# Reordering the tensor engine's work: second tile's key and query products started early, and the expert output transpose moved two steps behind

A Trainium2 kernel in raw Bass, reviewed for correctness before it was run.

## The reference

~~~python
import numpy as np
import jax
import jax.numpy as jnp
def _softmax(x, axis=-1):
    return jax.nn.softmax(x, axis=axis)
def _gelu(x):
    return jax.nn.gelu(x, approximate=True)
def _silu(x):
    return jax.nn.silu(x)
def _sigmoid(x):
    return jax.nn.sigmoid(x)
def _layernorm(x, axis=-1, eps=1e-05):
    m = jnp.mean(x, axis=axis, keepdims=True)
    v = jnp.var(x, axis=axis, keepdims=True)
    return (x - m) / jnp.sqrt(v + eps)
def _scatter_add(tgt, idx, src, axis=0):
    return tgt.at[idx].add(src)
def _segment_sum(src, seg, n):
    return jax.ops.segment_sum(src, seg, n)
kernel_name = 'mk_xattn_ffn_d1_seqx_r8_f02107'
def setup_inputs(seed: int=0):
    np.random.seed(seed)
    _w = jnp.asarray
    def _rec_inputs():
        import jax
        import jax.numpy as jnp
        _rk = jax.random.key(seed)
        x = 0.0001212 + 1 * jax.random.normal(jax.random.fold_in(_rk, 1), (128, 64, 128), jnp.float32)
        _lenS = 64 - jax.random.randint(jax.random.fold_in(_rk, 7), (128,), 0, max(1, 64 // 4) + 1, jnp.int32)
        _lenS2 = 64 - jax.random.randint(jax.random.fold_in(_rk, 8), (128,), 0, max(1, 64 // 4) + 1, jnp.int32)
        _ctx_1024P = jax.random.normal(jax.random.fold_in(_rk, 11), (128, 16, 128), jnp.float32)
        _ctx_1024c = jax.random.dirichlet(jax.random.fold_in(_rk, 511), 0.3 * jnp.ones((16,), jnp.float32), (128, 64))
        _ctx_1024t = jnp.einsum('bsk,bkd->bsd', _ctx_1024c, _ctx_1024P)
        _ctx_1024t = _ctx_1024t * jax.lax.rsqrt(jnp.mean(jnp.square(_ctx_1024t)) + 1e-12) * 0.953939
        ctx_1024 = -0.000125008 + 0.999885 * (_ctx_1024t + 0.3 * jax.random.normal(jax.random.fold_in(_rk, 611), (128, 64, 128), jnp.float32))
        return (x, ctx_1024)
    x, ctx_1024 = _rec_inputs()
    def _L0_xattn_setup():
        import jax, jax.numpy as jnp
        import numpy as np
        B, L, D_MODEL, N_HEADS = (4, 1024, 128, 16)
        D_DEPTH = D_MODEL // N_HEADS
        def _split_heads(x):
            b, l, _ = x.shape
            return x.reshape(b, l, N_HEADS, D_DEPTH).transpose(0, 2, 1, 3)
        def _combine_heads(x):
            b, _, l, _ = x.shape
            return x.transpose(0, 2, 1, 3).reshape(b, l, D_MODEL)
        key = jax.random.key(seed)
        ks = jax.random.split(key, 8)
        s = 1.0 / np.sqrt(D_MODEL)
        return {'v': jax.random.normal(ks[0], (B, L, D_MODEL), dtype=jnp.float32), 'k': jax.random.normal(ks[1], (B, L, D_MODEL), dtype=jnp.float32), 'q': jax.random.normal(ks[2], (B, L, D_MODEL), dtype=jnp.float32), 'wq_w': jax.random.normal(ks[3], (D_MODEL, D_MODEL), dtype=jnp.float32) * s, 'wq_b': jnp.zeros((D_MODEL,), jnp.float32), 'wk_w': jax.random.normal(ks[4], (D_MODEL, D_MODEL), dtype=jnp.float32) * s, 'wk_b': jnp.zeros((D_MODEL,), jnp.float32), 'wv_w': jax.random.normal(ks[5], (D_MODEL, D_MODEL), dtype=jnp.float32) * s, 'wv_b': jnp.zeros((D_MODEL,), jnp.float32), 'wc_w': jax.random.normal(ks[6], (D_MODEL, D_MODEL), dtype=jnp.float32) * s, 'wc_b': jnp.zeros((D_MODEL,), jnp.float32)}
    _L0_xattn_all = _L0_xattn_setup()
    _L0_xattn_in = {k: v for k, v in _L0_xattn_all.items() if k in ('wq_w', 'wq_b', 'wk_w', 'wk_b', 'wv_w', 'wv_b', 'wc_w', 'wc_b')}
    del _L0_xattn_all
    def _L0_ffn_setup():
        import jax, jax.numpy as jnp
        import numpy as np
        D, H, O, E, TOPK = (128, 512, 128, 8, 2)
        B, S = (4, 128)
        key = jax.random.key(seed)
        ks = jax.random.split(key, 12)
        std = 0.02
        return {'hidden_states': jax.random.normal(ks[0], (B, S, D), dtype=jnp.float32), 'norm_weight': jnp.ones((D,), dtype=jnp.float32), 'router_w': jax.random.normal(ks[1], (E, D), dtype=jnp.float32) * std, 'sw1': jax.random.normal(ks[2], (D, H), dtype=jnp.float32) * (1.0 / np.sqrt(D)), 'sb1': jnp.zeros((H,), dtype=jnp.float32), 'sw2': jax.random.normal(ks[3], (H, O), dtype=jnp.float32) * (1.0 / np.sqrt(H)), 'sb2': jnp.zeros((O,), dtype=jnp.float32), 'ew1': jax.random.normal(ks[4], (E, D, H), dtype=jnp.float32) * (1.0 / np.sqrt(D)), 'eb1': jnp.zeros((E, H), dtype=jnp.float32), 'ew2': jax.random.normal(ks[5], (E, H, O), dtype=jnp.float32) * (1.0 / np.sqrt(H)), 'eb2': jnp.zeros((E, O), dtype=jnp.float32)}
    _L0_ffn_all = _L0_ffn_setup()
    _L0_ffn_in = {k: v for k, v in _L0_ffn_all.items() if k in ('norm_weight', 'router_w', 'sw1', 'sb1', 'sw2', 'sb2', 'ew1', 'eb1', 'ew2', 'eb2')}
    del _L0_ffn_all
    return {'x': x, 'ctx_1024': ctx_1024, 'L0_xattn_wq_w': _L0_xattn_in['wq_w'], 'L0_xattn_wq_b': _L0_xattn_in['wq_b'], 'L0_xattn_wk_w': _L0_xattn_in['wk_w'], 'L0_xattn_wk_b': _L0_xattn_in['wk_b'], 'L0_xattn_wv_w': _L0_xattn_in['wv_w'], 'L0_xattn_wv_b': _L0_xattn_in['wv_b'], 'L0_xattn_wc_w': _L0_xattn_in['wc_w'], 'L0_xattn_wc_b': _L0_xattn_in['wc_b'], 'L0_ffn_norm_weight': _L0_ffn_in['norm_weight'], 'L0_ffn_router_w': _L0_ffn_in['router_w'], 'L0_ffn_sw1': _L0_ffn_in['sw1'], 'L0_ffn_sb1': _L0_ffn_in['sb1'], 'L0_ffn_sw2': _L0_ffn_in['sw2'], 'L0_ffn_sb2': _L0_ffn_in['sb2'], 'L0_ffn_ew1': _L0_ffn_in['ew1'], 'L0_ffn_eb1': _L0_ffn_in['eb1'], 'L0_ffn_ew2': _L0_ffn_in['ew2'], 'L0_ffn_eb2': _L0_ffn_in['eb2']}
def reference(x, ctx_1024, L0_xattn_wq_w, L0_xattn_wq_b, L0_xattn_wk_w, L0_xattn_wk_b, L0_xattn_wv_w, L0_xattn_wv_b, L0_xattn_wc_w, L0_xattn_wc_b, L0_ffn_norm_weight, L0_ffn_router_w, L0_ffn_sw1, L0_ffn_sb1, L0_ffn_sw2, L0_ffn_sb2, L0_ffn_ew1, L0_ffn_eb1, L0_ffn_ew2, L0_ffn_eb2):
    import jax
    import jax.numpy as jnp
    def _L0_xattn_ref(v, k, q, wq_w, wq_b, wk_w, wk_b, wv_w, wv_b, wc_w, wc_b):
        import jax, jax.numpy as jnp
        import numpy as np
        B, L, D_MODEL, N_HEADS = (4, 1024, 128, 16)
        D_DEPTH = D_MODEL // N_HEADS
        def _split_heads(x):
            b, l, _ = x.shape
            return x.reshape(b, l, N_HEADS, D_DEPTH).transpose(0, 2, 1, 3)
        def _combine_heads(x):
            b, _, l, _ = x.shape
            return x.transpose(0, 2, 1, 3).reshape(b, l, D_MODEL)
        q_heads = jax.nn.elu(_split_heads(q @ wq_w + wq_b)) + 1.0
        k_heads = jax.nn.elu(_split_heads(k @ wk_w + wk_b)) + 1.0
        v_heads = _split_heads(v @ wv_w + wv_b)
        k_cumsum = jnp.cumsum(k_heads, axis=1)
        attn_free = q_heads * (k_heads / k_cumsum) * v_heads
        return _combine_heads(attn_free) @ wc_w + wc_b
    def _L0_ffn_ref(hidden_states, norm_weight, router_w, sw1, sb1, sw2, sb2, ew1, eb1, ew2, eb2):
        import jax, jax.numpy as jnp
        import numpy as np
        D, H, O, E, TOPK = (128, 512, 128, 8, 2)
        B, S = (4, 128)
        b, s, d = hidden_states.shape
        var = jnp.mean(jnp.square(hidden_states), axis=-1, keepdims=True)
        normed = hidden_states * jax.lax.rsqrt(var + 1e-08) * norm_weight
        shared = jnp.maximum(normed @ sw1 + sb1, 0.0) @ sw2 + sb2
        flat = normed.reshape(-1, d)
        T = flat.shape[0]
        probs = jax.nn.sigmoid(flat @ router_w.T)
        scores, idx = jax.lax.top_k(probs, TOPK)
        w = scores / (jnp.sum(scores, axis=-1, keepdims=True) + 1e-06)
        comb = jnp.zeros((T, E), dtype=flat.dtype)
        comb = comb.at[jnp.arange(T)[:, None], idx].add(w)
        h = jnp.maximum(jnp.einsum('td,edh->teh', flat, ew1) + eb1[None, :, :], 0.0)
        eo = jnp.einsum('teh,eho->teo', h, ew2) + eb2[None, :, :]
        routed = jnp.einsum('teo,te->to', eo, comb)
        return shared + routed.reshape(b, s, -1)
    x = x + _L0_xattn_ref(ctx_1024, ctx_1024, _layernorm(x, axis=-1), L0_xattn_wq_w, L0_xattn_wq_b, L0_xattn_wk_w, L0_xattn_wk_b, L0_xattn_wv_w, L0_xattn_wv_b, L0_xattn_wc_w, L0_xattn_wc_b)
    x = x + _L0_ffn_ref(_layernorm(x, axis=-1), L0_ffn_norm_weight, L0_ffn_router_w, L0_ffn_sw1, L0_ffn_sb1, L0_ffn_sw2, L0_ffn_sb2, L0_ffn_ew1, L0_ffn_eb1, L0_ffn_ew2, L0_ffn_eb2)
    return x
_drawn_inputs = setup_inputs
def setup_inputs(seed=0):
    import zlib
    import numpy as np
    out = dict(_drawn_inputs(seed))
    spreads = {'L0_xattn_wq_b': (0.0, 0.1),
     'L0_xattn_wk_b': (0.0, 0.1),
     'L0_xattn_wv_b': (0.0, 0.1),
     'L0_xattn_wc_b': (0.0, 0.1),
     'L0_ffn_norm_weight': (1.0, 0.2),
     'L0_ffn_sb1': (0.0, 0.1),
     'L0_ffn_sb2': (0.0, 0.1),
     'L0_ffn_eb1': (0.0, 0.1),
     'L0_ffn_eb2': (0.0, 0.1)}
    factors = {}
    for name, (base, spread) in spreads.items():
        noise = np.random.default_rng([zlib.crc32(name.encode()), seed]).standard_normal(out[name].shape)
        drawn = base * np.exp(spread * noise) if base else spread * noise
        out[name] = jnp.asarray(drawn.astype(out[name].dtype))
    for name, factor in factors.items():
        out[name] = (out[name] * factor).astype(out[name].dtype)
    return out
~~~

## The kernel before

This version passed the check below.

Parts that the change does not touch are left out, as marked.

~~~python
from contextlib import ExitStack
import numpy as np
import concourse.bass as bass
from concourse import mybir
F32 = mybir.dt.float32
F32R = mybir.dt.float32r
BF16 = mybir.dt.bfloat16
I32 = mybir.dt.int32
U32 = mybir.dt.uint32
ALU = mybir.AluOpType
ACT = mybir.ActivationFunctionType
AX = mybir.AxisListType.X
P = 128
D = 128
HID = 512
HC = HID // P
E = 8
TOPK = 2
HEADS, DEPTH = 16, 8
TOKENS = 128 * 64
SUB = 4
TILE = P * SUB
TILES = TOKENS // TILE
LN_EPS = 1e-5
RMS_EPS = 1e-8
COMB_EPS = 1e-6
SIG_ONE, SIG_ZERO = 16.635532, -88.0
COL_W, COL_ID, ROW = D, D + E, 140
REGION = TOKENS + TILE
PAD_ROW = E * REGION
X_ROWS = PAD_ROW + TILE
XTILES = TOPK * TOKENS // TILE + E - 1
OUT_ROWS = TOKENS + TILE
COL_B1, COL_B2, COL_HOT, EXTRA = 0, HC, HC + 1, HC + 1 + E
CM_IDENT, CM_BEFORE, CM_ONES, CM_HEADS = 0, P, 2 * P, 3 * P
CS_BASE, CS_EXPERT, CS_ID = 4 * P, 4 * P + SUB * E, 4 * P + SUB * E + E
CS_WHOLE = CS_ID + SUB
CS_SIGN = CS_WHOLE + 1
CONSTS = CS_SIGN + 1
TB_STEP, TB_UPTO, TB_TILE, TB_REG = 0, E * TILES, E * TILES + E * E, E * TILES + E * E + XTILES
TABLES = TB_REG + E
V_BQ, V_BK, V_BV, V_NW, V_SB1 = 0, 1, 2, 3, 4
VECS = V_SB1 + HC
def constants():
# ... lines 45 to 51 left out
    c[:, CS_BASE:CS_BASE + SUB * E] = np.tile(np.arange(E) * REGION, SUB)
# ... lines 53 to 57 left out
    t[0, TB_STEP:TB_UPTO] = np.tile(np.arange(TILES) * TILE, E)
# ... lines 59 to 62 left out
class Tile:
    def __init__(self, group, offset, period=2, tiles=TILES):
# ... lines 65 to 68 left out
        self.n = group * period + offset
    def later(self, k):
        return Tile(self.group, self.offset + k, self.period, self.tiles)
    def at_least(self, k):
        return not self.static or self.n >= k
    def exists(self):
        return not self.static or 0 <= self.n < self.tiles
def token_kernel(nc, x, ctx_in, wq, wk, wv, wc, vecs, bias_rows, router, sw1, sw2, ew1, ew2, extra, consts, tables,
                 rows_dram, out):
    with ExitStack() as stack:
        def sb(name, shape, dt=F32):
            return stack.enter_context(nc.sbuf_tensor("sb_" + name, shape, dt))
        def bank(name):
            return stack.enter_context(nc.psum_tensor("ps_" + name, [P, TILE], F32))
        def sem(name):
            return stack.enter_context(nc.semaphore(name))
# ... lines 85 to 106 left out
        HI, LO = 0, 1
# ... lines 108 to 133 left out
        DEEP = 3
# ... lines 135 to 149 left out
        w2b = [sb(f"w2b{k}", [P, HC, D]) for k in range(DEEP)]
        exb = [sb(f"exb{k}", [P, EXTRA]) for k in range(DEEP)]
        yb = [m[:].rearrange("p (s d) -> p s d", s=SUB) for m in (k_exp, k_lin, q_exp)]
        tok = [sb(f"tok{k}", [P, SUB], I32) for k in range(DEEP)]
        w_pick, w_row = sb("w_pick", [P, SUB, E]), [sb(f"w_row{k}", [P, SUB]) for k in range(DEEP)]
        xs = [[sb(f"xs{part}{k}", [P, TILE], F32R) for part in "hl"] for k in range(DEEP)]
        w1s = [[sb(f"w1{part}{k}", [P, HID], F32R) for part in "hl"] for k in range(DEEP)]
        w2s = [[sb(f"w2{part}{k}", [P, HC, D], F32R) for part in "hl"] for k in range(DEEP)]
        hs = [[sb(f"h{part}{k}", [P, HC, TILE], F32R) for part in "hl"] for k in range(DEEP)]
        b = [bank(f"b{k}") for k in range(8)]
        ps_ctxT, ps_xT, ps_k, ps_v, ps_q, ps_csum = b[0], b[1], b[2], b[3], b[4], b[6]
        ps_proj, ps_nT, ps_y = b[6], b[5], b[4]
        ps_h = [b[5], b[0], b[1], b[2]]
        ps_logit, ps_rank = b[7][:, 0:SUB * E], b[7][:, 64:64 + SUB * E]
        ps_count = b[6][:, 0:2 * E]
        pb_xT, pb_h, pb_yT, pb_y = b[0], b[1:5], b[5], b[6]
        ident, heads = cst[:, CM_IDENT:CM_IDENT + P], cst[:, CM_HEADS:CM_HEADS + P]
        base = cst[:, CS_BASE:CS_BASE + SUB * E].rearrange("p (s e) -> p s e", s=SUB)
        expert_no = cst[:, CS_EXPERT:CS_EXPERT + E]
        id0 = cst[:, CS_ID:CS_ID + SUB]
        consts_in = sem("consts_in")
        attention_in, ffn_in = sem("attention_in"), sem("ffn_in")
        ATTENTION_IN, FFN_IN = 16 * 6, 16 * 4
        x_in, c_in = pair_of(sem, "x_in"), pair_of(sem, "c_in")
        setup = sem("setup")
        ctxT_ps, xT_ps, k_ps, v_ps, q_ps = (sem(n) for n in ("ctxT_ps", "xT_ps", "k_ps", "v_ps", "q_ps"))
        csum_ps, proj_ps = sem("csum_ps"), sem("proj_ps")
        bias_steps, bias_sb = sem("bias_steps"), sem("bias_sb")
        rank_ps, nT_ps, logit_ps = sem("rank_ps"), sem("nT_ps"), sem("logit_ps")
        h_ps, y_ps, count_ps = sem("h_ps"), sem("y_ps"), sem("count_ps")
        ctxT_sb, k_parts, q_parts = sem("ctxT_sb"), sem("k_parts"), sem("q_parts")
        xn_sb, rows_sb, e_sb = sem("xn_sb"), sem("rows_sb"), sem("e_sb")
        h_sb = sem("h_sb")
        xnT_sb, kT_sb, qT_sb = sem("xnT_sb"), sem("kT_sb"), sem("qT_sb")
        nT_sb, n_hi, n_lo = sem("nT_sb"), sem("n_hi"), sem("n_lo")
        ws1_hi, ws1_lo = sem("ws1_hi"), sem("ws1_lo")
        inv_sb, qk_sb, qkn_sb, attn_sb = sem("inv_sb"), sem("qk_sb"), sem("qkn_sb"), sem("attn_sb")
        place_sb, placed_sb, slot_f_sb, slot_sb = (sem(n) for n in ("place_sb", "placed_sb", "slot_f_sb", "slot_sb"))
        key_sb, routed, out_ready, x2_sb = sem("key_sb"), sem("routed"), sem("out_ready"), sem("x2_sb")
        counted, seen_sb = sem("counted"), sem("seen_sb")
        route = sem("route")
        ROUTE_STEPS, CHOSEN = 9, 6
# ... lines 192 to 197 left out
        SCATTERS = TOPK * SUB
# ... lines 199 to 205 left out
        exb_in = [sem(f"exb_in{k}") for k in range(DEEP)]
        bxT_ps, bh_ps, byT_ps, by_ps = sem("bxT_ps"), sem("bh_ps"), sem("byT_ps"), sem("by_ps")
        xs_hi, xs_lo = sem("xs_hi"), sem("xs_lo")
        w1_hi, w1_lo, w2_hi, w2_lo = sem("w1_hi"), sem("w1_lo"), sem("w2_hi"), sem("w2_lo")
        h_hi, h_lo = sem("h_hi"), sem("h_lo")
        byT_sb, by_sb = sem("byT_sb"), sem("by_sb")
        pick_sb, w_sb = sem("pick_sb"), sem("w_sb")
        added = sem("added")
        ADDED = 16 * SUB
# ... lines 215 to 217 left out
        FIRST = Tile(0, 0)
        SCAT_ALL = 16 * SCATTERS * TILES // 2
        def pipeline(engine, step):
# ... lines 221 to 225 left out
            for t in range(TILES - 2, TILES + 2):
                step(Tile(0, t))
        def experts(engine, step, drain):
            for k in range(2 * DEEP):
                step(Tile(0, k, DEEP, XTILES))
# ... lines 231 to 236 left out
        XFIRST = Tile(0, 0, DEEP, XTILES)
        def carry_wait_dve():
            nc.vector.memset(carried[:, 1:2], 0.0)
        def carry_wait_pool(earlier):
            if not isinstance(earlier, int) or earlier > 0:
                nc.gpsimd.wait_ge(pool_carried, earlier)
            nc.gpsimd.tensor_tensor(carried[:, 0:1], minus_half[:, 0:1], minus_half[:, 0:1], ALU.mult
# ... lines 244 to 246 left out
        def _(sp):
            def load(t):
                if not t.exists():
                    return
                src = x_t[bass.ds(t.n, 1)].rearrange("a p n -> (a p) n")
                src_c = c_t[bass.ds(t.n, 1)].rearrange("a p n -> (a p) n")
                if t.at_least(2):
                    sp.wait_ge(x2_sb, t.n - 1)
                    sp.wait_ge(ctxT_ps, t.n - 1)
                sp.dma_start(x_sb[t.par][:], src).then_inc(x_in[t.par], 16)
                sp.dma_start(c_sb[t.par][:], src_c).then_inc(c_in[t.par], 16)
            def store(t):
                if not t.exists():
                    return
                sp.wait_ge(out_ready, t.n + 1)
                sp.dma_start(out_t[bass.ds(t.n, 1)].rearrange("a p n -> (a p) n"),
                             out_sb[t.par][:]).then_inc(stored[t.par], 16)
            sp.dma_start(x_sb[0][:], x_t[0]).then_inc(x_in[0], 16)
            sp.dma_start(cst[:], consts).then_inc(consts_in, 16)
            sp.dma_start(c_sb[0][:], c_t[0]).then_inc(c_in[0], 16)
            for dst, src in ((w_k, wk), (vec, vecs), (w_q, wq), (w_v, wv), (w_c, wc)):
                sp.dma_start(dst[:], src).then_inc(attention_in, 16)
            sp.dma_start(bias_in[:], bias_rows.rearrange("p (m n) -> p m n", m=2)).then_inc(attention_in, 16)
            sp.dma_start(x_sb[1][:], x_t[1]).then_inc(x_in[1], 16)
            sp.dma_start(c_sb[1][:], c_t[1]).then_inc(c_in[1], 16)
# ... lines 272 to 280 left out
            def step(t):
                if t.at_least(2) and not (t.static and t.n == TILES + 1):
                    store(t.later(-2))
                if t.exists():
                    load(t.later(2))
            pipeline(sp, step)
            def load_weights(t):
                if not t.exists():
                    return
                e = sp.value_load(expert_of[0:1, bass.ds(t.n, 1)], min_val=0, max_val=E - 1)
                if t.at_least(DEEP):
                    sp.wait_ge(w2_lo, t.n - DEEP + 1)
                    sp.wait_ge(w1_lo, t.n - DEEP + 1)
# ... lines 294 to 297 left out
            def load_extra(t):
                if not t.exists():
                    return
                e = sp.value_load(expert_of[0:1, bass.ds(t.n, 1)], min_val=0, max_val=E - 1)
                if t.at_least(DEEP):
                    sp.wait_ge(byT_sb, t.n - DEEP + 1)
                sp.dma_start(exb[t.par][:], extra[bass.ds(e, 1)].rearrange("a p n -> (a p) n")
                             ).then_inc(exb_in[t.par], 16)
            def load_rows(t):
                if not t.exists():
                    return
                row = sp.value_load(row_of[0:1, bass.ds(t.n, 1)], min_val=0, max_val=PAD_ROW)
                if t.static and t.n < DEEP:
                    k = t.n
                    pads = sp.value_load(need_pads[0:1, k:k + 1], min_val=16, max_val=16 * (E + 1))
# ... lines 313 to 316 left out
                    sp.wait_ge(scattered[1], last_rows)
                if t.at_least(DEEP):
                    sp.wait_ge(w_sb, t.n - DEEP + 1)
                sp.dma_start(xb[t.par][:], rows_dram[bass.ds(row, TILE)].rearrange("(p s) n -> p (s n)", s=SUB)
# ... lines 321 to 324 left out
            load_extra(XFIRST)
            load_weights(XFIRST.later(1))
            load_rows(XFIRST.later(1))
            load_rows(XFIRST.later(2))
            load_weights(XFIRST.later(2))
            store(Tile(0, TILES - 1))
            sp.wait_ge(pads_in, 16 * (E + 1))
            for k in range(2):
                sp.wait_ge(scattered[k], SCAT_ALL)
            def step(t):
                load_weights(t.later(DEEP))
                load_extra(t.later(1))
                load_rows(t.later(DEEP))
            experts(sp, step, 0)
            sp.wait_ge(added, ADDED * XTILES)
        @block.tensor
        def _(pe):
            mm, tr = nc.tensor.matmul, nc.tensor.transpose
            pe.wait_ge(consts_in, 16)
            def turn(dst, src):
                for s in range(SUB):
                    last = tr(dst[:, s * P:(s + 1) * P], src(s), ident)
                return last
            def product(dst, stationary, moving, start=True, stop=True):
                mm(dst, stationary(HI), moving(HI), start=start, stop=False)
                mm(dst, stationary(HI), moving(LO), start=False, stop=False)
                return mm(dst, stationary(LO), moving(HI), start=False, stop=stop)
            PROJ_BIAS, SHARED_BIAS = 0, 1
            def add_bias(dst, which):
                mm(dst, ones_r[:], bias_parts[:, which, :], start=True, stop=False, skip_group_check=True)
            def turn_context(t):
                if t.exists():
                    pe.wait_ge(c_in[t.par], 16 * (t.half + 1))
                    turn(ps_ctxT, lambda s: c_sb[t.par][:, s, :]).then_inc(ctxT_ps, 1)
            def step(t):
                u, v = t.later(-1), t.later(-2)
                has_u, has_v = u.exists(), v.exists()
                def hidden(c):
                    product(ps_h[c][:], lambda part: ws1[part][:, c * P:(c + 1) * P],
                            lambda part: ns[v.par][part][:]).then_inc(h_ps, 1)
                def second(c):
                    pe.wait_ge(h_sb, v.n * HC + c + 1)
                    for s in range(SUB):
                        last = mm(ps_y[:, s * D:(s + 1) * D], hT[:, c, s * P:(s + 1) * P], w_s2[:, c, :],
                                  start=False, stop=(c == HC - 1), skip_group_check=True)
                    if c == HC - 1:
                        last.then_inc(y_ps, 1)
                def first_result():
                    if t.exists():
                        pe.wait_ge(q_parts, t.n + 1)
                    else:
                        pe.wait_ge(out_ready, v.n)
                    add_bias(ps_y[:], SHARED_BIAS)
                    second(0)
                if t.exists():
                    pe.wait_ge(xn_sb, t.n + 1)
                    if t.at_least(3):
                        pe.wait_ge(h_sb, (t.n - 2) * HC)
                    turn(ps_xT, lambda s: xn[:, s, :]).then_inc(xT_ps, 1)
                if not t.exists() and not has_u and has_v:
                    pe.wait_ge(route, v.n * ROUTE_STEPS + CHOSEN)
                    pe.wait_ge(seen_sb, v.n)
                    pe.wait_ge(x2_sb, TILES)
                    mm(ps_count[:, E:2 * E], ones_b[:], seen[:], start=True, stop=True, skip_group_check=True)
                    mm(ps_count[:, 0:E], ones_b[:], seen[:], start=True, stop=False, skip_group_check=True)
                    for s in range(SUB):
                        last = mm(ps_count[:, 0:E], ones_b[:], chosen[:, s, :], start=False, stop=(s == SUB - 1),
                                  skip_group_check=True)
                    last.then_inc(count_ps, 1)
                if has_v:
                    pe.wait_ge(route, v.n * ROUTE_STEPS + CHOSEN)
                    every = chosen[:].rearrange("p s e -> p (s e)")
                    by_sub = ps_rank.rearrange("p (s e) -> p s e", s=SUB)
                    mm(ps_rank, before_b[:], every, start=True, stop=False)
                    for s in range(SUB - 1):
                        mm(by_sub[:, s + 1:SUB, :], ones_b[:],
                           chosen[:, s:s + 1, :].to_broadcast([P, SUB - 1 - s, E]),
                           start=False, stop=False, skip_group_check=True)
                    if v.at_least(1):
                        pe.wait_ge(seen_sb, v.n)
                    mm(by_sub, ones_b[:], seen[:].unsqueeze(1).to_broadcast([P, SUB, E]),
                       start=False, stop=True).then_inc(rank_ps, 1)
                if t.exists():
                    if t.static and t.n == 0:
                        pe.wait_ge(attention_in, ATTENTION_IN)
                    pe.wait_ge(ctxT_sb, t.n + 1)
                    mm(ps_k[:], w_k[:], ctxT[:], start=True, stop=True).then_inc(k_ps, 1)
                    pe.wait_ge(xnT_sb, t.n + 1)
                    if t.at_least(3):
                        pe.wait_ge(out_ready, t.n - 2)
                    mm(ps_q[:], w_q[:], xnT[:], start=True, stop=True).then_inc(q_ps, 1)
                    mm(ps_v[:], w_v[:], ctxT[:], start=True, stop=True).then_inc(v_ps, 1)
                if has_v:
                    pe.wait_ge(n_lo, v.n + 1)
                    pe.wait_ge(n_hi, v.n + 1)
                    if v.static and v.n == 0:
                        pe.wait_ge(ws1_lo, 1)
                    hidden(0)
                if t.exists():
                    pe.wait_ge(kT_sb, t.n + 1)
                    if t.at_least(1):
                        pe.wait_ge(x2_sb, t.n)
                    mm(ps_csum[:], heads, kT[:], start=True, stop=True).then_inc(csum_ps, 1)
                if has_v:
                    if t.exists():
                        pe.wait_ge(xnT_sb, t.n + 1)
                    hidden(1)
                    hidden(2)
                    if t.exists():
                        pe.wait_ge(k_parts, t.n + 1)
                    hidden(3)
                    if not t.exists():
                        first_result()
                    pe.wait_ge(h_sb, v.n * HC + 1)
                if has_u:
                    pe.wait_ge(rows_sb, u.n + 1)
                    turn(ps_nT, lambda s: rows[u.par][:, s, 0:D]).then_inc(nT_ps, 1)
                if has_v:
                    if t.exists():
                        first_result()
                    else:
                        second(1)
                if has_u:
                    pe.wait_ge(nT_sb, u.n + 1)
                    if u.at_least(1):
                        pe.wait_ge(place_sb, u.n)
                    for s in range(SUB):
                        last = mm(ps_logit[:, s * E:(s + 1) * E], nT[:, s * P:(s + 1) * P], w_r[:],
                                  start=True, stop=True)
                    last.then_inc(logit_ps, 1)
                if has_v:
                    if t.exists():
                        second(1)
                    second(2)
                    second(3)
                if t.exists():
                    pe.wait_ge(ctxT_sb, t.n + 1)
                turn_context(t.later(1))
                if t.exists():
                    pe.wait_ge(attn_sb, t.n + 1)
                    if t.static and t.n == 0:
                        pe.wait_ge(bias_sb, 1)
                        pe.wait_ge(ffn_in, FFN_IN)
                    add_bias(ps_proj[:], PROJ_BIAS)
                    for s in range(SUB):
                        last = mm(ps_proj[:, s * D:(s + 1) * D], attnT[:, s * P:(s + 1) * P], w_c[:],
                                  start=False, stop=True, skip_group_check=True)
                    last.then_inc(proj_ps, 1)
            turn_context(FIRST)
            pipeline(pe, step)
            def turn_in(t):
                pe.wait_ge(xb_in[t.par], 16 * (t.half + 1))
                if t.at_least(1):
                    pe.wait_ge(xs_lo, t.n)
                turn(pb_xT, lambda s: xb[t.par][:, s, 0:D]).then_inc(bxT_ps, 1)
            def expert_step(t):
                v = t.later(-1)
                def hidden(c):
                    if t.exists():
                        if t.at_least(1):
                            pe.wait_ge(h_hi, (t.n - 1) * HC + c + 1)
                        product(pb_h[c][:], lambda part: w1s[t.par][part][:, c * P:(c + 1) * P],
                                lambda part: xs[t.par][part][:]).then_inc(bh_ps, 1)
                if t.exists():
                    pe.wait_ge(xs_lo, t.n + 1)
                    pe.wait_ge(w1_lo, t.n + 1)
                hidden(0)
                if t.later(1).exists():
                    turn_in(t.later(1))
                for c in range(1, 3):
                    hidden(c)
                if v.exists():
                    pe.wait_ge(w2_lo, v.n + 1)
                    for c in range(HC):
                        pe.wait_ge(h_lo, v.n * HC + c + 1)
                        last = product(pb_yT[:], lambda part: w2s[v.par][part][:, c, :],
                                       lambda part: hs[v.par][part][:, c, :], c == 0, c == HC - 1)
                    last.then_inc(byT_ps, 1)
                for c in range(3, HC):
                    hidden(c)
                if v.exists():
                    pe.wait_ge(byT_sb, v.n + 1)
                    if v.at_least(1):
                        pe.wait_ge(by_sb, v.n)
                    turn(pb_y, lambda s: yT[:, s * P:(s + 1) * P]).then_inc(by_ps, 1)
            pe.wait_ge(out_ready, TILES)
            turn_in(XFIRST)
            experts(pe, expert_step, 1)
        @block.scalar
        def _(act):
            fn = nc.scalar.activation
            def feature(col):
                return vec[:, col:col + 1]
            def normalise(which, dst, src):
                for s in range(SUB):
                    last = fn(dst(s), src(s), ACT.Identity, bias=shift[which][:, s:s + 1],
                              scale=rstd[which][:, s:s + 1])
                return last
            def norm_x(t):
                if t.exists():
                    act.wait_ge(shift_sb[0], t.n + 1)
                    normalise(0, lambda s: xn[:, s, :], lambda s: x_sb[t.par][:, s, :]).then_inc(xn_sb, 1)
            def copy_context(t):
                if t.exists():
                    act.wait_ge(ctxT_ps, t.n + 1)
                    fn(ctxT[:], ps_ctxT[:], ACT.Copy).then_inc(ctxT_sb, 1)
            norm_x(FIRST)
            copy_context(FIRST)
            act.wait_ge(attention_in, ATTENTION_IN)
            def step(t):
                u, v = t.later(-1), t.later(-2)
                has_u, has_v = u.exists(), v.exists()
                def hidden(c):
                    act.wait_ge(h_ps, v.n * HC + c + 1)
                    fn(hT[:, c, :], ps_h[c][:], ACT.Relu, bias=feature(V_SB1 + c)).then_inc(h_sb, 1)
                if t.exists():
                    act.wait_ge(xT_ps, t.n + 1)
                    fn(xnT[:], ps_xT[:], ACT.Copy).then_inc(xnT_sb, 1)
                    act.wait_ge(k_ps, t.n + 1)
                    fn(k_exp[:], ps_k[:], ACT.Exp, bias=feature(V_BK))
                    fn(k_lin[:], ps_k[:], ACT.Relu, bias=feature(V_BK)).then_inc(k_parts, 1)
                if t.exists():
                    act.wait_ge(q_ps, t.n + 1)
                    fn(q_exp[:], ps_q[:], ACT.Exp, bias=feature(V_BQ))
                    fn(q_lin[:], ps_q[:], ACT.Relu, bias=feature(V_BQ)).then_inc(q_parts, 1)
                if has_v:
                    if v.at_least(1):
                        act.wait_ge(y_ps, v.n)
                    hidden(0)
                if has_u:
                    act.wait_ge(shift_sb[1], u.n + 1)
                    if u.at_least(2):
                        act.wait_ge(scattered[u.par], 16 * SCATTERS * u.half)
                    normalise(1, lambda s: rows[u.par][:, s, 0:D], lambda s: x2[u.par][:, s, :]
                              ).then_inc(rows_sb, 1)
                if has_v:
                    hidden(1)
                    hidden(2)
                if has_u:
                    act.wait_ge(nT_ps, u.n + 1)
                    if u.at_least(1):
                        act.wait_ge(n_lo, u.n)
                        act.wait_ge(logit_ps, u.n)
                    fn(nT[:], ps_nT[:], ACT.Identity, scale=feature(V_NW)).then_inc(nT_sb, 1)
                    fn(ns[u.par][HI][:], ps_nT[:], ACT.Identity, scale=feature(V_NW)).then_inc(n_hi, 1)
                if has_v:
                    hidden(3)
                if has_u:
                    act.wait_ge(key_sb, u.n + 1)
                    fn(e_neg[:], key[:], ACT.Exp, scale=-1.0).then_inc(e_sb, 1)
                norm_x(t.later(1))
                copy_context(t.later(1))
            pipeline(act, step)
            act.wait_ge(pad_at_sb, 1)
            for e in range(E):
                at = act.value_load(pad_at[0:1, e:e + 1], min_val=e * REGION, max_val=e * REGION + TOKENS)
                act.dma_start(rows_dram[bass.ds(at, TILE)].rearrange("(p s) n -> p (s n)", s=SUB),
                              pad[:]).then_inc(pads_in, 16)
            def rows_high(t):
                if t.exists():
                    act.wait_ge(bxT_ps, t.n + 1)
                    fn(xs[t.par][HI][:], pb_xT[:], ACT.Identity, scale=feature(V_NW)).then_inc(xs_hi, 1)
            def expert_step(t):
                v = t.later(-1)
                def hidden(c):
                    bias = exb[t.par][:, COL_B1 + c:COL_B1 + c + 1]
                    act.wait_ge(bh_ps, t.n * HC + c + 1)
                    if t.at_least(1):
                        act.wait_ge(h_lo, (t.n - 1) * HC + c + 1)
                    fn(hT[:, c, :], pb_h[c][:], ACT.Relu, bias=bias)
                    fn(hs[t.par][HI][:, c, :], pb_h[c][:], ACT.Relu, bias=bias).then_inc(h_hi, 1)
                rows_high(t.later(1))
                if t.exists():
                    act.wait_ge(exb_in[t.par], 16 * (t.half + 1))
                    for c in range(2):
                        hidden(c)
                if v.exists():
                    act.wait_ge(byT_ps, v.n + 1)
                    fn(yT[:], pb_yT[:], ACT.Identity, bias=exb[v.par][:, COL_B2:COL_B2 + 1]).then_inc(byT_sb, 1)
                if t.exists():
                    for c in range(2, HC):
                        hidden(c)
            rows_high(XFIRST)
            experts(act, expert_step, 1)
        @block.gpsimd
        def _(pool):
            def scatter(t, which, subs=range(SUB)):
                for s in subs:
                    pool.indirect_dma_start(
                        rows_dram, bass.IndirectOffsetOnAxis(ap=slot[t.par][:, which, s:s + 1], axis=0),
                        rows[t.par][:, s, :], None).then_inc(scattered[t.par], 16)
            def raise_power(which, t):
                pool.wait_ge(spread_sb[which], t.n + 1)
                nc.gpsimd.tensor_tensor(rstd[which][:], spread[which][:], minus_half[:], ALU.pow
                                        ).then_inc(power[which], 1)
                pool.wait_ge(power[which], t.n + 1)
                nc.gpsimd.tensor_tensor(shift[which][:], neg_mean[which][:], rstd[which][:], ALU.mult
                                        ).then_inc(shift_sb[which], 1)
            raise_power(0, FIRST)
            def step(t):
                u, v = t.later(-1), t.later(-2)
                has_v = v.exists()
                if u.exists():
                    raise_power(1, u)
                if has_v:
                    pool.wait_ge(slot_sb, v.n + 1)
                    pool.wait_ge(routed, v.n + 1)
                    pool.wait_ge(rows_sb, v.n + 1)
                    carry_wait_pool(v.n)
                    scatter(v, 0, range(0, 2))
                if t.exists():
                    pool.wait_ge(qT_sb, t.n + 1)
                    pool.wait_ge(kT_sb, t.n + 1)
                    nc.gpsimd.tensor_tensor(qk[:], qT[:], kT[:], ALU.mult).then_inc(qk_sb, 1)
                if t.later(1).exists():
                    raise_power(0, t.later(1))
                if has_v:
                    scatter(v, 0, range(2, SUB))
                    scatter(v, 1)
            pipeline(pool, step)
            def second_low(t):
                if t.exists():
                    pool.wait_ge(w2_hi, t.n + 1)
                    nc.gpsimd.tensor_tensor(w2s[t.par][LO][:], w2b[t.par][:], w2s[t.par][HI][:].bitcast(F32),
                                            ALU.subtract).then_inc(w2_lo, 1)
            def expert_step(t):
                w = t.later(-2)
                if w.exists():
                    pool.wait_ge(by_sb, w.n + 1)
                    if w.at_least(1):
                        pool.wait_ge(added, ADDED * w.n)
                    carry_wait_pool(TILES + w.n)
                    for s in range(SUB):
                        pool.indirect_dma_start(
                            out, bass.IndirectOffsetOnAxis(ap=tok[w.par][:, s:s + 1], axis=0),
                            yb[w.par][:, s, :], None, compute_op=ALU.add).then_inc(added, 16)
                second_low(t.later(1))
            second_low(XFIRST)
            for k in range(2):
                pool.wait_ge(stored[k], 16 * TILES // 2)
            pool.wait_ge(dummies_in, 16)
            experts(pool, expert_step, 2)
        @block.vector
        def _(dve):
# ... lines 669 to 690 left out
            def spreads(which, t):
                dve.wait_ge(stat[which], 2 * t.n + 2)
                if t.at_least(1):
                    dve.wait_ge(shift_sb[which], t.n)
                v_.tensor_scalar(neg_mean[which][:], mv[which][:, :, 0], -1.0, None, ALU.mult)
# ... lines 696 to 717 left out
            dve.wait_ge(setup, 1)
            dve.wait_ge(attention_in, ATTENTION_IN)
            v_.tensor_copy(ones_r[:], cst[0:2, CM_ONES:CM_ONES + P])
            v_.tensor_scalar(bias_share[:], bias_in[:], cst[0:2, CS_WHOLE:CS_WHOLE + 1], None, ALU.mult)
# ... lines 722 to 735 left out
            def choose(u):
# ... lines 737 to 752 left out
                wait(u, 5)
                if u.at_least(1):
                    dve.wait_ge(rank_ps, u.n)
                done(v_.tensor_tensor(chosen[:], hot[:, 0], hot[:, 1], ALU.add))
# ... lines 757 to 765 left out
            def finish_rows(v):
                wait(v, 9)
                if v.at_least(2):
                    dve.wait_ge(scattered[v.par], 16 * SCATTERS * v.half)
                v_.tensor_tensor(rows[v.par][:, :, COL_W:COL_W + E], score[:, :, 0:E],
# ... lines 771 to 778 left out
            def step(t):
                n, u, v = t.later(1), t.later(-1), t.later(-2)
                has_t, has_n, has_u, has_v = t.exists(), n.exists(), u.exists(), v.exists()
                if has_u:
# ... lines 783 to 829 left out
                if has_t:
                    dve.wait_ge(q_parts, t.n + 1)
                    v_.scalar_tensor_tensor(qT[:], q_exp[:], 1.0, q_lin[:], ALU.min, ALU.add
                                            ).then_inc(qT_sb, 1)
                if has_n:
                    spreads(0, n)
# ... lines 836 to 857 left out
                if has_v:
# ... lines 859 to 861 left out
                    v_.tensor_tensor(out_sb[v.par][:].rearrange("p s d -> p (s d)"), ps_y[:],
                                     x2[v.par][:].rearrange("p s d -> p (s d)"), ALU.add).then_inc(out_ready, 1)
                if has_t:
                    dve.wait_ge(proj_ps, t.n + 1)
                    if has_v:
                        dve.wait_ge(out_ready, v.n + 1)
                    v_.tensor_tensor(x2[t.par][:].rearrange("p s d -> p (s d)"), ps_proj[:],
                                     x_sb[t.par][:].rearrange("p s d -> p (s d)"), ALU.add).then_inc(x2_sb, 1)
# ... lines 870 to 911 left out
            def split_weights(t):
# ... lines 913 to 915 left out
                if t.at_least(DEEP):
                    dve.wait_ge(byT_ps, t.n - DEEP + 1)
                v_.tensor_copy(w1s[t.par][HI][:], w1b[t.par][:]).then_inc(w1_hi, 1)
                v_.tensor_copy(w2s[t.par][HI][:], w2b[t.par][:]).then_inc(w2_hi, 1)
                dve.wait_ge(w1_hi, t.n + 1)
                v_.tensor_tensor(w1s[t.par][LO][:], w1b[t.par][:], w1s[t.par][HI][:].bitcast(F32), ALU.subtract
                                 ).then_inc(w1_lo, 1)
            def rows_low(t):
                if t.exists():
                    dve.wait_ge(xs_hi, t.n + 1)
                    v_.scalar_tensor_tensor(xs[t.par][LO][:], pb_xT[:], feature(V_NW), xs[t.par][HI][:].bitcast(F32),
                                            ALU.mult, ALU.subtract).then_inc(xs_lo, 1)
            def expert_step(t):
                w = t.later(-2)
                def hidden_low(c):
                    dve.wait_ge(h_hi, t.n * HC + c + 1)
                    v_.tensor_tensor(hs[t.par][LO][:, c, :], hT[:, c, :], hs[t.par][HI][:, c, :].bitcast(F32),
                                     ALU.subtract).then_inc(h_lo, 1)
                if w.exists():
                    dve.wait_ge(by_ps, w.n + 1)
                    if w.at_least(DEEP):
                        dve.wait_ge(added, ADDED * (w.n - DEEP + 1))
                    v_.tensor_tensor(yb[w.par], pb_y.rearrange("p (s d) -> p s d", s=SUB),
                                     w_row[w.par][:].unsqueeze(2).to_broadcast([P, SUB, D]), ALU.mult
                                     ).then_inc(by_sb, 1)
                split_weights(t.later(1))
                rows_low(t.later(1))
# ... lines 943 to 959 left out
def kernel(**inputs):
# ... lines 961 to 968 left out
    bias_row = np.concatenate([np.tile(given(n), SUB) for n in (att + "wc_b", ffn + "sb2")])
# ... lines 970 to 985 left out
    aps = {name: nc.dram_tensor(name, a.shape, mybir.dt.from_np(a.dtype), kind="ExternalInput").ap()
           for name, a in arrays.items()}
    rows_dram = nc.dram_tensor("rows_dram", (X_ROWS, ROW), F32, kind="Internal").ap()
    out = nc.dram_tensor("out", (OUT_ROWS, D), F32, kind="ExternalOutput").ap()
# ... lines 990 to 993 left out
~~~

## The change

In the attention pipeline, the first step has no older tile to fill the tensor engine. It therefore now also transposes tile 1's normalised input and runs tile 1's key and query products while tile 0's attention is still being formed; step 1 skips them. In the expert phase, all four hidden products of a tile now run together, followed by the previous tile's second layer. The output bias and transpose trail by two steps, so the tensor engine no longer waits inside a step for the scalar engine's copy of that same step's second-layer result. The drains of both engines grow from 1 to 2 to match.

~~~diff
--- before.py
+++ after.py
@@ -355,8 +355,22 @@
             def turn_context(t):
                 if t.exists():
                     pe.wait_ge(c_in[t.par], 16 * (t.half + 1))
                     turn(ps_ctxT, lambda s: c_sb[t.par][:, s, :]).then_inc(ctxT_ps, 1)
+            def turn_x(t):
+                pe.wait_ge(xn_sb, t.n + 1)
+                if t.at_least(3):
+                    pe.wait_ge(h_sb, (t.n - 2) * HC)
+                turn(ps_xT, lambda s: xn[:, s, :]).then_inc(xT_ps, 1)
+            def keys_and_queries(t):
+                if t.static and t.n == 0:
+                    pe.wait_ge(attention_in, ATTENTION_IN)
+                pe.wait_ge(ctxT_sb, t.n + 1)
+                mm(ps_k[:], w_k[:], ctxT[:], start=True, stop=True).then_inc(k_ps, 1)
+                pe.wait_ge(xnT_sb, t.n + 1)
+                if t.at_least(3):
+                    pe.wait_ge(out_ready, t.n - 2)
+                mm(ps_q[:], w_q[:], xnT[:], start=True, stop=True).then_inc(q_ps, 1)
             def step(t):
                 u, v = t.later(-1), t.later(-2)
                 has_u, has_v = u.exists(), v.exists()
                 def hidden(c):
@@ -375,13 +389,11 @@
                     else:
                         pe.wait_ge(out_ready, v.n)
                     add_bias(ps_y[:], SHARED_BIAS)
                     second(0)
-                if t.exists():
-                    pe.wait_ge(xn_sb, t.n + 1)
-                    if t.at_least(3):
-                        pe.wait_ge(h_sb, (t.n - 2) * HC)
-                    turn(ps_xT, lambda s: xn[:, s, :]).then_inc(xT_ps, 1)
+                ahead, behind = t.static and t.n == 0, t.static and t.n == 1
+                if t.exists() and not behind:
+                    turn_x(t)
                 if not t.exists() and not has_u and has_v:
                     pe.wait_ge(route, v.n * ROUTE_STEPS + CHOSEN)
                     pe.wait_ge(seen_sb, v.n)
                     pe.wait_ge(x2_sb, TILES)
@@ -404,16 +416,10 @@
                         pe.wait_ge(seen_sb, v.n)
                     mm(by_sub, ones_b[:], seen[:].unsqueeze(1).to_broadcast([P, SUB, E]),
                        start=False, stop=True).then_inc(rank_ps, 1)
                 if t.exists():
-                    if t.static and t.n == 0:
-                        pe.wait_ge(attention_in, ATTENTION_IN)
-                    pe.wait_ge(ctxT_sb, t.n + 1)
-                    mm(ps_k[:], w_k[:], ctxT[:], start=True, stop=True).then_inc(k_ps, 1)
-                    pe.wait_ge(xnT_sb, t.n + 1)
-                    if t.at_least(3):
-                        pe.wait_ge(out_ready, t.n - 2)
-                    mm(ps_q[:], w_q[:], xnT[:], start=True, stop=True).then_inc(q_ps, 1)
+                    if not behind:
+                        keys_and_queries(t)
                     mm(ps_v[:], w_v[:], ctxT[:], start=True, stop=True).then_inc(v_ps, 1)
                 if has_v:
                     pe.wait_ge(n_lo, v.n + 1)
                     pe.wait_ge(n_hi, v.n + 1)
@@ -459,8 +465,12 @@
                     second(3)
                 if t.exists():
                     pe.wait_ge(ctxT_sb, t.n + 1)
                 turn_context(t.later(1))
+                if ahead:
+                    turn_x(t.later(1))
+                    pe.wait_ge(qT_sb, 1)
+                    keys_and_queries(t.later(1))
                 if t.exists():
                     pe.wait_ge(attn_sb, t.n + 1)
                     if t.static and t.n == 0:
                         pe.wait_ge(bias_sb, 1)
@@ -477,40 +487,38 @@
                 if t.at_least(1):
                     pe.wait_ge(xs_lo, t.n)
                 turn(pb_xT, lambda s: xb[t.par][:, s, 0:D]).then_inc(bxT_ps, 1)
             def expert_step(t):
-                v = t.later(-1)
+                v, w = t.later(-1), t.later(-2)
                 def hidden(c):
-                    if t.exists():
-                        if t.at_least(1):
-                            pe.wait_ge(h_hi, (t.n - 1) * HC + c + 1)
-                        product(pb_h[c][:], lambda part: w1s[t.par][part][:, c * P:(c + 1) * P],
-                                lambda part: xs[t.par][part][:]).then_inc(bh_ps, 1)
+                    if t.at_least(1):
+                        pe.wait_ge(h_hi, (t.n - 1) * HC + c + 1)
+                    product(pb_h[c][:], lambda part: w1s[t.par][part][:, c * P:(c + 1) * P],
+                            lambda part: xs[t.par][part][:]).then_inc(bh_ps, 1)
                 if t.exists():
                     pe.wait_ge(xs_lo, t.n + 1)
                     pe.wait_ge(w1_lo, t.n + 1)
-                hidden(0)
+                    hidden(0)
                 if t.later(1).exists():
                     turn_in(t.later(1))
-                for c in range(1, 3):
-                    hidden(c)
+                if w.exists():
+                    pe.wait_ge(byT_sb, w.n + 1)
+                    if w.at_least(1):
+                        pe.wait_ge(by_sb, w.n)
+                    turn(pb_y, lambda s: yT[:, s * P:(s + 1) * P]).then_inc(by_ps, 1)
+                if t.exists():
+                    for c in range(1, HC):
+                        hidden(c)
                 if v.exists():
                     pe.wait_ge(w2_lo, v.n + 1)
                     for c in range(HC):
                         pe.wait_ge(h_lo, v.n * HC + c + 1)
                         last = product(pb_yT[:], lambda part: w2s[v.par][part][:, c, :],
                                        lambda part: hs[v.par][part][:, c, :], c == 0, c == HC - 1)
                     last.then_inc(byT_ps, 1)
-                for c in range(3, HC):
-                    hidden(c)
-                if v.exists():
-                    pe.wait_ge(byT_sb, v.n + 1)
-                    if v.at_least(1):
-                        pe.wait_ge(by_sb, v.n)
-                    turn(pb_y, lambda s: yT[:, s * P:(s + 1) * P]).then_inc(by_ps, 1)
             pe.wait_ge(out_ready, TILES)
             turn_in(XFIRST)
-            experts(pe, expert_step, 1)
+            experts(pe, expert_step, 2)
         @block.scalar
         def _(act):
             fn = nc.scalar.activation
             def feature(col):
@@ -584,29 +592,26 @@
                 if t.exists():
                     act.wait_ge(bxT_ps, t.n + 1)
                     fn(xs[t.par][HI][:], pb_xT[:], ACT.Identity, scale=feature(V_NW)).then_inc(xs_hi, 1)
             def expert_step(t):
-                v = t.later(-1)
+                w = t.later(-2)
                 def hidden(c):
                     bias = exb[t.par][:, COL_B1 + c:COL_B1 + c + 1]
                     act.wait_ge(bh_ps, t.n * HC + c + 1)
                     if t.at_least(1):
                         act.wait_ge(h_lo, (t.n - 1) * HC + c + 1)
                     fn(hT[:, c, :], pb_h[c][:], ACT.Relu, bias=bias)
                     fn(hs[t.par][HI][:, c, :], pb_h[c][:], ACT.Relu, bias=bias).then_inc(h_hi, 1)
+                if w.exists():
+                    act.wait_ge(byT_ps, w.n + 1)
+                    fn(yT[:], pb_yT[:], ACT.Identity, bias=exb[w.par][:, COL_B2:COL_B2 + 1]).then_inc(byT_sb, 1)
                 rows_high(t.later(1))
                 if t.exists():
                     act.wait_ge(exb_in[t.par], 16 * (t.half + 1))
-                    for c in range(2):
-                        hidden(c)
-                if v.exists():
-                    act.wait_ge(byT_ps, v.n + 1)
-                    fn(yT[:], pb_yT[:], ACT.Identity, bias=exb[v.par][:, COL_B2:COL_B2 + 1]).then_inc(byT_sb, 1)
-                if t.exists():
-                    for c in range(2, HC):
+                    for c in range(HC):
                         hidden(c)
             rows_high(XFIRST)
-            experts(act, expert_step, 1)
+            experts(act, expert_step, 2)
         @block.gpsimd
         def _(pool):
             def scatter(t, which, subs=range(SUB)):
                 for s in subs:
~~~

## The check

The check is the build for the chip, then a run in the instruction-level simulator with its race detector on. The run must end, and the outputs must be finite and agree with the reference within bounds. The ways it can end:

A. it passes
B. a data race: two accesses to the same memory (SBUF, PSUM or DRAM) that nothing orders, a PSUM bank conflict among them
C. a semaphore race: a wait that different increments can meet, or an increment or clear that is not ordered with a wait and can change what the wait sees
D. deadlock or hang: instructions wait on each other for ever, whether the build finds the cycle, the simulator stops, or the run times out
E. NaN or inf turns up in an output or on the way
F. wrong values: finite, but they differ from the reference by more than the check allows
G. a read of memory that was never written or still holds another tile's data, or an access out of bounds
H. the build refuses the kernel: no space, an operand or instruction that the hardware rules do not allow, or a check of the builder such as low-precision accumulation
I. the chip stops the program with an error

## The review, before the run

**Attention, step 0 (`ahead`).** These are the buffers and banks used earlier than before.

- `ps_xT` (b[1]): its reader is ACT's `xnT` copy of tile 0. PE passed `xnT_sb >= 1` inside `keys_and_queries(0)`, so the overwrite is ordered.
- `xn`: ACT rewrites it for tile 1 after `xT_ps >= 1`. `turn_x(1)` waits `xn_sb >= 2`.
- `xnT`: ACT's second copy waits `xT_ps >= 2`, which PE posts after the tile 0 query product.
- `ps_k` (b[2]), `k_exp`, `k_lin`: PE waited `kT_sb >= 1` before `ps_csum`, so ACT and DVE are finished with tile 0.
- `ps_q` (b[4]), `q_exp`, `q_lin`: formerly covered by `attn_sb`, now by `pe.wait_ge(qT_sb, 1)`. DVE posts that after reading both buffers, and it had waited `q_parts`.
- `ctxT`: it is rewritten after `ctxT_ps >= 2`, posted after `ps_v(0)`. Step 1's `ps_v` still follows `ctxT_sb >= 2`, and `attn_sb >= 1` protects b[3].
- b[2] and b[4] also serve `ps_h[3]` and `ps_y`, but neither is used before step 2.

**Deadlock in step 0.** PE now needs `xn_sb >= 2` and `xnT_sb >= 2` before proj(0).

- The chain for `xn_sb` is DVE `spreads(0, n)`, Pool `raise_power(0, 1)`, then ACT `norm_x(1)`. DVE issues `spreads` after `qT` and before its wait on `proj_ps`.
- Pool needs only `qT_sb` and `kT_sb` of tile 0 first.
- ACT's copy of context 1 needs `turn_context(1)`, which PE issues before `turn_x(1)`. No cycle results.

**Counts.** `xT_ps`, `k_ps` and `q_ps` still rise once per tile. `ahead` covers tile 1 and `behind` suppresses it. Loop trips are not static, so both flags are false there.

**Expert phase, PE step t.** The order is h0(t), `turn_in(t+1)`, y-transpose(t-2), h1..h3(t), second layer(t-1).

- `pb_yT` (b[5]): second layer(t-1) overwrites what ACT read for t-2. PE waited `byT_sb >= w.n + 1` (t-1) in the same step.
- `yT`: ACT writes tile w after `byT_ps >= w+1`, and PE posts that after transposing w-1.
- `pb_y` (b[6]): guarded by `by_sb >= w.n`.
- `pb_h[c]`: the `h_hi` wait is unchanged. `hT` keeps its explicit `h_lo` wait.
- `hs`: three slots. Tile t-3's second layer ends in PE step t-2, before h0(t).
- `w1s`, `w2s`: DVE's split of t+1 waits `byT_ps >= t-1`, which covers tile t-2, the last user of that slot.
- `exb`: `load_extra(t+1)` reuses tile t-2's slot and waits `byT_sb >= t-1`. This is the later ACT read that now uses `exb[w.par]`. DVE's use of the slot is no less protected, because SP's `w_sb` wait in `load_rows` is unchanged.

**Cross-engine cycle.** DVE step t starts with `by_ps >= t-1`, now met in PE step t. That transpose needs ACT's first instruction of step t, which needs PE step t-1 and DVE step t-2. `by_sb >= t-2` comes from DVE step t-1. SP's `load_extra(t+1)` needs ACT step t and feeds ACT step t+1. Every edge goes backwards.

**Drain.** XTILES is 39. At t=39, PE transposes tile 37 and runs second layer 38. At t=40, it transposes 38. ACT matches with yT(37) and yT(38). Each of `byT_ps`, `byT_sb` and `by_ps` reaches 39, as ACT, PE and DVE respectively expect.

**PSUM rules and numerics.** Each fp32 output fits in one 2 KiB bank, the limit the Trainium skill's PSUM page gives. The second-layer group opens at `c == 0` and closes at `c == HC - 1` alone in b[5]. No arithmetic, dtype or accumulation order changes.

**Least trusted place.** The early tile 1 queries deserve the least trust. ACT may now write `k_exp` through `q_lin` before attention 0 ends. That would race only if an omitted attention intermediate shared one of those buffers. The visible aliases (`yb`) belong to the expert phase.

Chances: A 86%, B 6%, C 1%, D 3%, E 0.5%, F 1.5%, G 1%, H 0.8%, I 0.2%.

Forecast: A.

## The result

The version passed the check.

## Why

The pass fits the orderings below. They are read from the lines, and each variant named as a slip was not run.

**Expert phase, `pb_yT` and `yT`.** In PE step t the transpose of tile t-2 now stands before the second layer of tile t-1. Its `pe.wait_ge(byT_sb, w.n + 1)` proves that ACT has read tile t-2 out of b[5], so the second layer may overwrite that bank.

The same position protects `yT`. ACT writes tile t-1 into `yT` only after `byT_ps >= t`. PE raises that count with the last second-layer product, after it has transposed tile t-2 out of `yT`. With the transpose placed after the second layer, b[5] would be overwritten while ACT might still read it. ACT could also rewrite `yT` under the transpose.

**Expert phase, place of the copy on ACT.** On PE, the wait on `byT_sb` stands before hidden products 1 to 3 of tile t. On ACT, the `yT` copy that raises `byT_sb` is now the first work of the step. Had this copy of tile t-2 stood after `hidden(0)` and `hidden(1)`, a cycle would have formed at t = 2. PE would wait for `byT_sb >= 1` with `bh_ps` at 9. ACT, still before its copy, would wait in `hidden(1)` for `bh_ps >= 10`.

**Drain.** XTILES is 32 + 7 = 39. Tile 38 gets its second layer at step 39 and its transpose at step 40, so both engines need `experts(..., expert_step, 2)`. With a drain of 1 on both, `by_ps` would end at 38, while DVE's last `by_ps` wait needs 39. With a drain of 1 on ACT alone, PE would wait for `byT_sb >= 39` and ACT would stop at 38.

**Weight and bias slots.** At step t, `split_weights(t+1)` waits for `byT_ps >= t - 1`, which covers tile t-2, the last user of the slot. `load_extra(t+1)` waits for `byT_sb >= t - 1`, which covers the later read through `exb[w.par]`.

**Attention, step 0.** The early block stands after `turn_context(t.later(1))`. `keys_and_queries` for tile 1 waits for `ctxT_sb >= 2`. ACT raises that after `ctxT_ps >= 2`, and PE raises `ctxT_ps` in `turn_context`. With the block before that call, PE would wait for a count that depends on its own later instruction.

The key buffers are free because PE passed `kT_sb >= 1` before `ps_csum`. The query buffers are covered by `pe.wait_ge(qT_sb, 1)`. The lines also imply that order another way. `xn_sb >= 2` needs `shift_sb[0] >= 2`, and Pool computes tile 1's shift after its own wait on `qT_sb >= 1`. Dropping the explicit wait might therefore have been harmless.

**Counts.** `ahead` issues tile 1's three increments and `behind` suppresses them one step later. Without `behind`, `xT_ps` would reach 3 before tile 2 was transposed, and ACT could copy the wrong data. `ps_v` stays in step 1. It follows the `ctxT_sb >= 2` and `attn_sb >= 1` that PE already waited for.

**Not settled.** The DVE lines that produce `kT`, `attnT` and the choice weights are left out, so their own waits are known only through the pass. No run isolates either half of the change, and none shows whether it is faster.

## On a chip

The banks are still shared between engines and kept apart only by semaphores. The Trainium skill's PSUM page says that two engines meeting in one bank and quadrant on a chip raise an error and can return wrong data; by the code, the shown accesses that moved are ordered. No chip run is shown, so the gain in time and the agreement on silicon are open.

## The review in hindsight

The forecast was right. The deciding step was treating the three engines' expert steps as one graph: "That transpose needs ACT's first instruction of step t, which needs PE step t-1 and DVE step t-2", followed by "Every edge goes backwards." Some edges in fact stay within step t, such as PE's transpose on ACT's first copy, but they close no cycle. The check rests on the `yT` copy standing at the front of ACT's step; the same copy of tile t-2 placed after `hidden(1)` would lock PE and ACT at t = 2. The drain was counted to 39 for all three semaphores rather than assumed.

The review also saw that `yT` is protected by PE's program order and not by a wait of its own.

A further small imprecision: it credits the query buffers to the new `qT_sb` wait alone. The path through Pool's `raise_power(0, t.later(1))` already orders them by the lines shown. The place it trusted least, a hidden alias of `k_exp` through `q_lin` in left-out lines, was a fair doubt, and the pass found no race there.

## What to carry to other kernels

When a stage is moved one step later, recount the drain of every engine that takes part, and check that each final semaphore count meets the last wait on it. When a wait moves ahead of other work on one engine, check that the instruction that satisfies it does not follow, on its own engine, something that needs that work. For a single buffer with no wait of its own, find the program order that protects it, and check that the new order keeps the read before the signal that lets the next write start. When one trip's work is issued early, match the early issue with exactly one skip.
